# A change to a kernel

A Trainium2 kernel in raw Bass. Each change is traced through the code before it is run; then its result is given, and at the end why.

## The inputs

The reference program's inputs, by name, type and shape:

~~~text
x: float32 [4, 96, 32, 32]
L0_conv_weight: float32 [96, 96, 96]
L0_conv_bias: float32 [96]
L0_conv_mask: float32 [96, 96, 96]
L1_conv_in_proj_w: float32 [384, 96]
L1_conv_conv_w: float32 [192, 1, 3, 3]
L1_conv_conv_b: float32 [192]
L1_conv_x_proj_w: float32 [4, 38, 192]
L1_conv_dt_proj_w: float32 [4, 192, 6]
L1_conv_dt_proj_b: float32 [4, 192]
L1_conv_A_log: float32 [4, 192, 16]
L1_conv_Ds: float32 [4, 192]
L1_conv_ln_g: float32 [192]
L1_conv_ln_b: float32 [192]
L1_conv_c1_w: float32 [384, 192, 1, 1]
L1_conv_c1_b: float32 [384]
L1_conv_bn1_g: float32 [384]
L1_conv_bn1_b: float32 [384]
L1_conv_bn1_m: float32 [384]
L1_conv_bn1_v: float32 [384]
L1_conv_c2_w: float32 [384, 1, 3, 3]
L1_conv_c2_b: float32 [384]
L1_conv_bn2_g: float32 [384]
L1_conv_bn2_b: float32 [384]
L1_conv_bn2_m: float32 [384]
L1_conv_bn2_v: float32 [384]
L1_conv_c3_w: float32 [96, 384, 1, 1]
L1_conv_c3_b: float32 [96]
L1_conv_se1_w: float32 [48, 96]
L1_conv_se1_b: float32 [48]
L1_conv_se2_w: float32 [96, 48]
L1_conv_se2_b: float32 [96]
L2_attn_Wqkv: float32 [96, 288]
L2_attn_bqkv: float32 [288]
L2_attn_Wff: float32 [96, 96]
L2_attn_bff: float32 [96]
L2_ffn_W1: float32 [384, 96]
L2_ffn_b1: float32 [384]
L2_ffn_W2: float32 [96, 384]
L2_ffn_b2: float32 [96]
L3_attn_Wqkv: float32 [96, 288]
L3_attn_bqkv: float32 [288]
L3_attn_Wff: float32 [96, 96]
L3_attn_bff: float32 [96]
L3_ffn_W1: float32 [384, 96]
L3_ffn_b1: float32 [384]
L3_ffn_W2: float32 [96, 384]
L3_ffn_b2: float32 [96]
~~~

## The kernel

This version passes the check below. Parts that the changes do not touch are left out, as marked.

~~~python
from contextlib import ExitStack
import numpy as np
import concourse.bass as bass
from concourse import mybir
ALU = mybir.AluOpType
ACT = mybir.ActivationFunctionType
F32 = mybir.dt.float32
I32 = mybir.dt.int32
BF16 = mybir.dt.bfloat16
F16 = mybir.dt.float16
F8 = mybir.dt.float8e5
AX = mybir.AxisListType.X
NB, C, HW = 4, 96, 32
L = HW * HW
HL = L // 2
PW = HW + 2
E, R, N, K = 192, 6, 16, 4
EB = E - 128
Q = 32
HID = 4 * C
NH, D = 6, C // 6
CH = 128
NCH = L // CH
NT = 6
GN_EPS, LN_EPS, BN_EPS, PHI_EPS = 1e-5, 1e-5, 1e-5, 1e-12
LOG_EXP = "natural_log_exp_and_others"
FLAT = 2.0 ** -26
OFF01 = [[(0, [Q + 4 * t + q] * Q) for q in range(4)] for t in range(8)]
OFF2 = [[(q % 2, [2 * Q + 2 * t + q // 2] * Q) for q in range(4)] for t in range(16)]
DIAG = [[[(j, [Q * j + (r + 4 * t + q) % Q for r in range(Q)]) for q in range(4)] for t in range(5)] for j in range(3)]
PAIRS = [(OFF01[t], 0, 1, t) for t in range(8)] + [(OFF2[t], 3, 2, 8 + t) for t in range(16)] \
    + [(DIAG[j][t], j, j, 24 + t) for j in range(3) for t in range(5)]
NPAIR = len(PAIRS)
NSEL = 29
REPLICA = [[0, 0, 0, 0], [1, 1, 1, 1], [2, 2, 2, 2], [0, 1, 0, 1]]
def pair_index():
# ... lines 37 to 40 left out
    for t, (rows, _, _, _) in enumerate(PAIRS):
        for q, (blk, ds) in enumerate(rows):
            for r in range(Q):
                a, b = Q * blk + r, ds[r]
                c[Q * q + r, t], d[Q * q + r, t] = a, b
                key = (min(a, b), max(a, b))
                if key not in seen:
                    seen.add(key)
# ... lines 49 to 51 left out
COLS = {}
NCOL = 0
for _name, _n in (("conv_w", 18), ("conv_b", 2), ("ln_g", 2), ("ln_b", 2), ("dt_b", 6), ("Ds", 8), ("c1_b", 3),
                  ("bn1_g", 3), ("bn1_b", 3), ("bn1_m", 3), ("bn1_v", 3), ("c2_w", 27), ("c2_b", 3), ("bn2_g", 3),
                  ("bn2_b", 3), ("bn2_m", 3), ("bn2_v", 3), ("c3_b", 1), ("se1_b", 1), ("se2_b", 1), ("bias0", 1),
# ... lines 57 to 60 left out
WEIGHTS = [
# ... lines 62 to 67 left out
    ("w_qkv3", (C, 3 * C), F32), ("w_ff3", (C, C), F32), ("b_kv3", (1, 2 * 2 * C), F32),
    ("w_1_3", (C, HID), F32), ("w_2_3", (128, 3 * C), F32),
]
CONSTS = [
    ("k_sel", (C, NSEL * 128), F32), ("k_rep", (C, 4 * 128), F32), ("k_grp", (C, C), F32), ("k_one", (128, 128), F32),
    ("k_id", (128, 128), F32), ("k_tri", (128, 128), F32), ("k_fold", (128, 64), F32), ("k_head", (C, C), F32),
    ("k_use", (128, 2 * NPAIR), F32),
]
EVENTS = """setup_w setup_dma pair_dma x_in out_dma setup pair_sym pad_zero
 g0_sum g0_mean g0_nm g0_sq g0_var g0_ve g0_rs g0_xn g1_sum g1_mean g1_nm g1_sq g1_var g1_ve g1_rs g1_xn
 pooled rep_mm rep_hi rep_sb rep_split pair_bc pair_pp pair_mm l0_out
 inproj xi_pad z_sb conv xi_sig xi_done xs_pool xs_act proj proj_act proj_dve
 dt_mm dt_x dt_nabs dt_u dt_w dt_t dt_t2 dt_pool dt_v dec_max dec_tr flag
 f_tr f_vt f_g f_gm f_h f_hs f_y f_yo path_dve
 s_sel s_bc s_act s_step s_pre s_out setup_act c_rows xb_free
 comb fold ys lm_mean lm_xc lm_sq lm_var lm_rs lm_u c1_mm c1_act c2_dve c2_act c3_mm t3 se1 se1_r se2 se2_e l1_out
 a2_mean a2_xc a2_sq a2_var a2_rs a2_xn kv2 q2 kvs2 vk2 vkm2 m12 m1s2 att2 ao2
 b2_mean b2_xc b2_sq b2_var b2_rs b2_xn up2 up16_2 up8_2 dn2 dn16_2 fo2
 a3_mean a3_xc a3_sq a3_var a3_rs a3_xn kv3 q3 kvs3 vk3 vkm3 m13 m1s3 att3 ao3
 b3_mean b3_xc b3_sq b3_var b3_rs b3_xn up3 up16_3 up8_3 dn3 dn16_3 fo3
 dve_own act_own pool_own""".split()
ACT_OWN, DVE_OWN = 20, 109
SETUP = 16 * (len([n for n, _, _ in WEIGHTS if not n.startswith("pair")]) + len(CONSTS))
def hybrid_kernel(nc, x_dram, out_dram, w, k):
    with ExitStack() as ctx:
        def sb(name, shape, dt=F32):
            return ctx.enter_context(nc.sbuf_tensor(name, shape, dt))
        ev = {n: ctx.enter_context(nc.semaphore(n)) for n in EVENTS}
        pa = ctx.enter_context(nc.psum_tensor("pa", [128, L], F32))
        pb = ctx.enter_context(nc.psum_tensor("pb", [128, L], F32))
        pc = ctx.enter_context(nc.psum_tensor("pc", [128, L], F32))
        px = ctx.enter_context(nc.psum_tensor("px", [128, L], F32))
        ps3 = [pa, pb, pc]
        W = {n: sb(n, [shape[0], shape[1]]) for n, shape, _ in WEIGHTS
             if not n.startswith("pair") and not n.startswith("w_1_") and not n.startswith("w_2_")
             and not n.startswith("b_kv")}
        KC = {n: sb(n, [shape[0], shape[1]], BF16 if n == "k_sel" else dt) for n, shape, dt in CONSTS}
        bkv = {2: sb("bkv2", [128, 4 * C]), 3: sb("bkv3", [128, 4 * C])}
        w1q = {2: sb("w1q2", [C, HID], F8), 3: sb("w1q3", [C, HID], F8)}
        w2q = {2: sb("w2q2", [128, 3 * C], F8), 3: sb("w2q3", [128, 3 * C], F8)}
        wsym = sb("wsym", [128, NPAIR * C])
        cols = W["cols"]
        derived = sb("derived", [128, 64])
        tiny = sb("tiny", [128, 64])
        b8 = sb("b8", [128, 8], F8)
        ssum = sb("ssum", [128, 16])
        flag_f = sb("flag_f", [1, 8])
        flag_i = sb("flag_i", [1, 8], I32)
        x0 = sb("x0", [C, L])
        pad0 = sb("pad0", [C, PW * PW])
        rep = sb("rep", [128, 4 * L])
        pooled = sb("pooled", [C, L])
        split = sb("split", [C, 3 * L], BF16)
        pp = sb("pp", [128, 2 * HL])
        xa = sb("xa", [C, L])
        xb = sb("xb", [C, L])
        z = sb("z", [128, 2 * L])
        V = sb("V", [128, NT * L])
        Y = sb("Y", [128, NT * L])
        T = sb("T", [128, 2 * L])
        TMP = sb("TMP", [128, 9 * L])
        def wait_alone(engine, sem, value):
            with engine.register() as reg:
                engine.reg_mov(reg, value)
                engine.wait_ge(ev["setup"], 1)
                engine.wait_ge(sem, reg)
        def row(buf, i, rows=128):
            return buf[0:rows, i * L:(i + 1) * L]
        def col(name, i=0, rows=128, base=0):
            o = COLS[name] + i
            return cols[base:base + rows, o:o + 1]
        def img(ap):
            return ap.rearrange("p (h w) -> p h w", w=HW)
        def c_dir(d, c):
            return c_rows[d][:, c * CH:(c + 1) * CH]
        c_rows = [xb, row(TMP, 4), row(TMP, 7), row(TMP, 8)]
        def flip_img(ap):
            return ap.rearrange("p (w h) -> p h w", h=HW)
        D_S1, D_B1, D_S2, D_B2, D_DSA, D_DSB, D_NSE2, D_B1Q, D_B2Q, D_EPS, D_SIG, D_AMAX = 0, 3, 6, 9, 12, 13, 14, 15, 21, 23, 24, 25
        D_ONE = 31
        D_TMP = 32
        def dcol(i, rows=128):
            return derived[0:rows, i:i + 1]
        pads1 = TMP[:, 0:2 * PW * PW].rearrange("p (t h w) -> p t h w", t=2, w=PW)
        pads2 = TMP[:, 0:3 * PW * PW].rearrange("p (t h w) -> p t h w", t=3, w=PW)
        PAD3 = 3 * PW * PW
        small = sb("small", [C, 2 * C])
        vk_sb, m1_sb = small[:, 0:C], small[:, C:2 * C]
        x8 = row(V, 2, C).bitcast(F8)[:, 0:L]
        h16 = [row(Y, m).bitcast(F16)[:, 0:L] for m in range(3)]
        hb = [row(V, 3 + m).bitcast(F16)[:, 0:L] for m in range(3)]
        h8 = [row(Y, 3 + m).bitcast(F8)[:, 0:L] for m in range(3)]
# ... lines 160 to 183 left out
        def _(pe):
            mm = nc.tensor.matmul
            def group_norm(g, s):
                pe.wait_ge(ev[g + "_sum"], s + 1)
                mm(px[0:C, 0:1], KC["k_grp"][:, :], tiny[0:C, 0:1], start=True, stop=True).then_inc(ev[g + "_mean"], 1)
                pe.wait_ge(ev[g + "_sq"], s + 1)
                mm(px[0:C, 1:2], KC["k_grp"][:, :], tiny[0:C, 2:3], start=True, stop=True).then_inc(ev[g + "_var"], 1)
            def layer_norm(g, s, x, sq, ready):
                pe.wait_ge(ev[ready], s + 1)
                for h in range(2):
                    last = mm(pa[0:C, h * HL:(h + 1) * HL], KC["k_one"][0:C, 0:C], x[:, h * HL:(h + 1) * HL], start=True, stop=True)
                last.then_inc(ev[g + "_mean"], 1)
                pe.wait_ge(ev[g + "_sq"], s + 1)
                for h in range(2):
                    last = mm(pb[0:C, h * HL:(h + 1) * HL], KC["k_one"][0:C, 0:C], sq[:, h * HL:(h + 1) * HL], start=True, stop=True)
                last.then_inc(ev[g + "_var"], 1)
# ... lines 200 to 226 left out
            def layer1_in(s):
# ... lines 228 to 237 left out
                for t in range(2):
                    for h in range(2):
                        cs = slice(h * HL, (h + 1) * HL)
                        mm(ps3[t][:, cs], W["w_xp"][:, t * 128:(t + 1) * 128], xiA[:, cs], start=True, stop=False)
                        last = mm(ps3[t][:, cs], W["w_xp"][0:EB, 256 + t * 128:256 + (t + 1) * 128], xiB[:, cs],
                                  start=False, stop=True)
                    last.then_inc(ev["proj"], 1)
                pe.wait_ge(ev["proj_act"], s * 4 + 4)
                pe.wait_ge(ev["proj_dve"], s * 4 + 4)
                for j in range(NT):
                    if j >= 3:
                        pe.wait_ge(ev["dt_x"], s * NT + j - 2)
                    p = ps3[j % 3]
                    for h in range(2):
                        cs = slice(h * HL, (h + 1) * HL)
                        if j < K:
                            last = mm(p[:, cs], W["w_dt"][Q * j:Q * j + Q, 0:128], T[Q * j:Q * j + Q, cs], start=True, stop=True)
                        else:
                            for b in range(2):
                                d = 2 * (j - K) + b
                                last = mm(p[64 * b:64 * b + 64, cs], W["w_dt"][Q * d:Q * d + Q, 128:E],
                                          T[Q * d:Q * d + Q, cs], start=True, stop=True)
                    last.then_inc(ev["dt_mm"], 1)
                pe.wait_ge(ev["dec_max"], s + 1)
                pe.transpose(pa[0:1, 0:128], tiny[:, 8:9], KC["k_id"][:, :]).then_inc(ev["dec_tr"], 1)
            def flat_scan(s):
                vt = [TMP[:, i * 896:(i + 1) * 896] for i in range(2)]
                gt = [TMP[:, 1792 + i * 512:1792 + (i + 1) * 512] for i in range(2)]
                hs = [TMP[:, 2816 + i * E:2816 + (i + 1) * E] for i in range(2)]
                def turn(c):
                    cs = slice(c * CH, (c + 1) * CH)
                    if c:
                        pe.wait_ge(ev["f_vt"], s * NCH + c)
                    for j in range(NT):
                        pe.transpose(pa[:, j * 128:(j + 1) * 128], V[:, j * L + c * CH:j * L + (c + 1) * CH], KC["k_id"][:, :])
                    pe.transpose(pa[:, 768:896], T[:, cs], KC["k_id"][:, :]).then_inc(ev["f_tr"], 1)
                    if c:
                        pe.wait_ge(ev["f_gm"], s * NCH + c)
                    for d in range(K):
                        last = mm(pb[:, d * 128:(d + 1) * 128], T[0:(128 if d else C), cs], c_dir(d, c), start=True, stop=True)
                    last.then_inc(ev["f_g"], 1)
                pe.wait_ge(ev["c_rows"], s * 8 + 8)
                turn(0)
                for c in range(NCH):
                    v, g, hb = vt[c % 2], gt[c % 2], hs[(c + 1) % 2]
                    if c + 1 < NCH:
                        turn(c + 1)
                    pe.wait_ge(ev["f_vt"], s * NCH + c + 1)
                    if c:
                        pe.wait_ge(ev["f_hs"], s * NCH + c)
                    for d in range(K):
                        o = HL + 0
                        mm(pb[Q * d:Q * d + Q, o:o + 128], v[:, 768 + Q * d:768 + Q * d + Q], v[:, d * 128:(d + 1) * 128],
                           start=True, stop=True)
                        b0 = (K + d // 2) * 128 + 64 * (d % 2)
                        last = mm(pb[Q * d:Q * d + Q, o + 128:o + E], v[:, 768 + Q * d:768 + Q * d + Q], v[:, b0:b0 + 64],
                                  start=True, stop=True)
                    last.then_inc(ev["f_h"], 1)
                    pe.wait_ge(ev["f_gm"], s * NCH + c + 1)
                    if c:
                        pe.wait_ge(ev["f_yo"], s * NCH + c)
                    for d in range(K):
                        gd = g[:, d * 128:(d + 1) * 128]
                        mm(pc[:, d * 128:(d + 1) * 128], v[:, d * 128:(d + 1) * 128], gd, start=True, stop=(c == 0))
                        if c:
                            mm(pc[:, d * 128:(d + 1) * 128], hb[0:(128 if d else C), 0:128], c_dir(d, c), start=False, stop=True)
                        j, b = K + d // 2, d % 2
                        dst = pc[64 * b:64 * b + 64, j * 128:(j + 1) * 128]
                        last = mm(dst, v[:, j * 128 + 64 * b:j * 128 + 64 * b + 64], gd, start=True, stop=(c == 0))
                        if c:
                            last = mm(dst, hb[0:(128 if d else C), 128:E], c_dir(d, c), start=False, stop=True)
                    last.then_inc(ev["f_y"], 1)
            def full_scan(s):
                for j in range(NT):
                    with pe.Fori(0, N) as n:
                        at = s * NT * N + j * N + n
                        pe.wait_ge(ev["s_sel"], at + 1)
                        for i, p in enumerate((pa, pb)):
                            for h in range(2):
                                last = mm(p[:, h * HL:(h + 1) * HL], TMP[:, 7 * L:7 * L + 128],
                                          T[:, i * L + h * HL:i * L + (h + 1) * HL], start=True, stop=True)
                        last.then_inc(ev["s_bc"], 1)
            def layer1_out(s):
# ... lines 321 to 338 left out
                for m in range(3):
                    for h in range(2):
                        cs = slice(h * HL, (h + 1) * HL)
                        mm(ps3[m][:, cs], W["w_c1"][:, m * 128:(m + 1) * 128], row(V, 0)[:, cs], start=True, stop=False)
                        last = mm(ps3[m][:, cs], W["w_c1"][0:EB, 384 + m * 128:384 + (m + 1) * 128], row(V, 1, EB)[:, cs],
                                  start=False, stop=True)
                    last.then_inc(ev["c1_mm"], 1)
# ... lines 346 to 377 left out
            def feed_forward(i, s, x, ready):
# ... lines 379 to 381 left out
                for m in range(3):
                    for h in range(2):
                        last = mm(ps3[m][:, h * HL:(h + 1) * HL], w1q[i][:, m * 128:(m + 1) * 128], x8[:, h * HL:(h + 1) * HL],
                                  start=True, stop=True)
                    last.then_inc(ev[f"up{i}"], 1)
# ... lines 387 to 394 left out
            with pe.Fori(0, NB) as s:
                layer0(s)
                layer1_in(s)
                wait_alone(pe, ev["flag"], s + 1)
                flat = pe.value_load(flag_i[0:1, 0:1], min_val=0, max_val=1)
                with pe.If(flat):
# ... lines 401 to 412 left out
        def _(act):
            fn = nc.scalar.activation
            own = Chain(act, ev["act_own"], ACT_OWN, wait_alone)
            def group_norm(g, s, x, junk):
                act.wait_ge(ev[g + "_nm"], s + 1)
                fn(junk, x, ACT.Square, bias=tiny[0:C, 1:2], accum_out=tiny[0:C, 2:3]).then_inc(ev[g + "_sq"], 1)
                act.wait_ge(ev[g + "_ve"], s + 1)
                own(fn(tiny[0:C, 4:5], tiny[0:C, 3:4], ACT.Ln), s)
                fn(tiny[0:C, 4:5], tiny[0:C, 4:5], ACT.Exp, scale=-0.5).then_inc(ev[g + "_rs"], 1)
            def inverse_root(g, s, rows, var, scale):
                act.wait_ge(ev[g + "_var"], s + 1)
                own(fn(row(Y, 4, rows), var, ACT.Ln, scale=scale, bias=dcol(D_EPS, rows)), s)
                own(fn(row(Y, 4, rows), row(Y, 4, rows), ACT.Exp, scale=-0.5), s)
                fn(row(Y, 5, rows), row(Y, 4, rows), ACT.Square).then_inc(ev[g + "_rs"], 1)
            def layer_norm(g, s):
                act.wait_ge(ev[g + "_xc"], s + 1)
                fn(row(V, 1, C), row(V, 0, C), ACT.Square).then_inc(ev[g + "_sq"], 1)
                inverse_root(g, s, C, pb[0:C, :], -1.0)
            def layer0(s):
                act.wait_ge(ev["x_in"], s * 16 + 16)
                group_norm("g0", s, x0[:, :], pooled[:, :])
                for j in range(4):
                    act.wait_ge(ev["rep_mm"], s * 4 + j + 1)
                    fn(row(rep, j), px[:, :], ACT.Copy).then_inc(ev["rep_sb"], 1)
                    if j < 3:
                        act.wait_ge(ev["rep_sb"], s * 4 + j + 1)
                        fn(split[:, j * L:(j + 1) * L], rep[0:C, j * L:(j + 1) * L], ACT.Copy).then_inc(ev["rep_hi"], 1)
            def layer1_in(s):
# ... lines 441 to 448 left out
                for i in range(2):
                    act.wait_ge(ev["conv"], s * 2 + i + 1)
                    fn(row(TMP, 6 + i), row(TMP, 3 + 2 * i), ACT.Sigmoid, bias=col("conv_b", i)).then_inc(ev["xi_sig"], 1)
                nc.scalar.preload_act_table_set(LOG_EXP)
                act.wait_ge(ev["xi_done"], s * 2 + 2)
                lo, hi = TMP[0:64, 4 * L:5 * L], TMP[64:128, 4 * L:5 * L]
                fn(V[0:64, 4 * L:5 * L], lo, ACT.Copy).then_inc(ev["xs_act"], 1)
                fn(V[64:128, 4 * L:5 * L], hi[:, ::-1], ACT.Copy).then_inc(ev["xs_act"], 1)
                fn(flip_img(V[0:64, 5 * L:6 * L]), img(lo), ACT.Copy).then_inc(ev["xs_act"], 1)
                fn(flip_img(V[64:128, 5 * L:6 * L])[:, ::-1, ::-1], img(hi), ACT.Copy).then_inc(ev["xs_act"], 1)
                for d in range(K):
                    act.wait_ge(ev["proj"], s * 2 + 1)
                    to_order(fn_copy, T[Q * d:Q * d + Q, 0:L], pa[Q * d:Q * d + Q, :], d).then_inc(ev["proj_act"], 1)
                dt_in(0, s)
                for j in range(NT):
                    if j + 1 < NT:
                        dt_in(j + 1, s)
                    act.wait_ge(ev["dt_nabs"], s * NT + j + 1)
                    own(fn(row(TMP, 2 + j % 2), row(TMP, 2 + j % 2), ACT.Exp), s)
                    fn(row(Y, j), row(TMP, 2 + j % 2), ACT.Ln, bias=one_col, accum_out=ssum[:, j:j + 1]).then_inc(ev["dt_u"], 1)
            def dt_in(j, s):
                act.wait_ge(ev["dt_mm"], s * NT + j + 1)
                if j >= 2:
                    act.wait_ge(ev["dt_t2"], s * NT + j - 1)
                fn(row(TMP, j % 2), ps3[j % 3][:, :], ACT.Identity, bias=col("dt_b", j)).then_inc(ev["dt_x"], 1)
            def fn_copy(out, in_):
                return fn(out, in_, ACT.Copy)
            def flat_scan(s):
                def out(c):
                    act.wait_ge(ev["f_y"], s * NCH + c + 1)
                    fn(Y[:, :].rearrange("p (j l) -> p j l", j=NT)[:, :, c * CH:(c + 1) * CH],
                       pc[:, 0:NT * CH].rearrange("p (j l) -> p j l", j=NT), ACT.Copy).then_inc(ev["f_yo"], 1)
                for c in range(NCH):
                    act.wait_ge(ev["f_tr"], s * NCH + c + 1)
                    if c >= 2:
                        act.wait_ge(ev["f_y"], s * NCH + c - 1)
                    fn(TMP[:, (c % 2) * 896:(c % 2 + 1) * 896], pa[:, 0:896], ACT.Copy).then_inc(ev["f_vt"], 1)
                    if c:
                        out(c - 1)
                out(NCH - 1)
            def full_scan(s):
                for j in range(NT):
                    with act.Fori(0, N) as n:
                        at = s * NT * N + j * N + n
                        act.wait_ge(ev["s_sel"], at + 1)
                        fn(row(TMP, 1), row(Y, j), ACT.Exp, scale=tiny[:, 12:13])
                        fn(row(TMP, 2), row(TMP, 0), ACT.Sigmoid, scale=tiny[:, 12:13], bias=dcol(D_SIG)).then_inc(ev["s_act"], 1)
                nc.scalar.preload_act_table_set(LOG_EXP)
            def layer1_out(s):
# ... lines 498 to 502 left out
                for m in range(3):
                    act.wait_ge(ev["c1_mm"], s * 3 + m + 1)
                    fn(pads2[:, m, 1:1 + HW, 1:1 + HW], img(ps3[m][:, :]), ACT.Relu, scale=dcol(D_S1 + m), bias=dcol(D_B1 + m)) \
                        .then_inc(ev["c1_act"], 1)
                for m in range(3):
                    act.wait_ge(ev["c2_dve"], s * 3 + m + 1)
                    fn(row(Y, m), row(TMP, 4 + m), ACT.Relu, scale=dcol(D_S2 + m), bias=dcol(D_B2 + m)).then_inc(ev["c2_act"], 1)
                act.wait_ge(ev["c3_mm"], s + 1)
                fn(row(V, 2, C), pa[0:C, :], ACT.Identity, bias=col("c3_b", 0, C), accum_out=tiny[0:C, 9:10]).then_inc(ev["t3"], 1)
                act.wait_ge(ev["se1"], s + 1)
                fn(tiny[0:48, 10:11], pb[0:48, 0:1], ACT.Relu, scale=1.0 / L, bias=col("se1_b", 0, 48)).then_inc(ev["se1_r"], 1)
                act.wait_ge(ev["se2"], s + 1)
                fn(tiny[0:C, 11:12], pb[0:C, HL:HL + 1], ACT.Exp, scale=-1.0, bias=dcol(D_NSE2, C)).then_inc(ev["se2_e"], 1)
            def attention(i, s):
                layer_norm(f"a{i}", s)
                act.wait_ge(ev[f"q{i}"], s + 1)
                own(fn(row(V, 3, C), pc[0:C, :], ACT.Identity, bias=col(f"bq{i}", 0, C)), s)
                act.wait_ge(ev[f"m1{i}"], s + 1)
                fn(m1_sb, pb[0:C, 0:C], ACT.Copy).then_inc(ev[f"m1s{i}"], 1)
            def feed_forward(i, s):
                layer_norm(f"b{i}", s)
                for m in range(3):
                    act.wait_ge(ev[f"up{i}"], s * 3 + m + 1)
                    fn(h16[m], ps3[m][:, :], ACT.Copy).then_inc(ev[f"up16_{i}"], 1)
                act.wait_ge(ev[f"dn{i}"], s + 1)
                fn(y16, pa[0:C, :], ACT.Copy).then_inc(ev[f"dn16_{i}"], 1)
            one_col = dcol(D_ONE)
            act.wait_ge(ev["setup_dma"], 1)
            nc.scalar.preload_act_table_set(LOG_EXP)
            own.k0(fn(derived[:, D_TMP + 6:D_TMP + 12], derived[:, D_TMP:D_TMP + 6], ACT.Ln))
            fn(derived[:, D_TMP + 6:D_TMP + 12], derived[:, D_TMP + 6:D_TMP + 12], ACT.Exp, scale=-0.5).then_inc(ev["setup_act"], 1)
            act.wait_ge(ev["setup"], 1)
            with act.Fori(0, NB) as s:
                own.start()
                layer0(s)
                layer1_in(s)
                wait_alone(act, ev["flag"], s + 1)
                flat = act.value_load(flag_i[0:1, 0:1], min_val=0, max_val=1)
                with act.If(flat):
                    flat_scan(s)
                    act.sem_inc(ev["s_act"], NT * N)
                with act.Else():
# ... lines 545 to 553 left out
        def _(dve):
            v = nc.vector
            own = Chain(dve, ev["dve_own"], DVE_OWN, wait_alone)
            mul, add, sub = ALU.mult, ALU.add, ALU.subtract
            def newton(g, s, out, first, square, value):
                own(v.tensor_tensor(square, square, value, mul), s)
                own(v.tensor_scalar(square, square, -0.5, 1.5, mul, add), s)
                own(v.tensor_tensor(out, first, square, mul), s)
            def group_norm(g, s, x, out, scale):
                v.reduce_sum(tiny[0:C, 0:1], x, AX).then_inc(ev[g + "_sum"], 1)
                dve.wait_ge(ev[g + "_mean"], s + 1)
# ... lines 565 to 569 left out
                newton(g, s, tiny[0:C, 6:7], tiny[0:C, 4:5], tiny[0:C, 5:6], tiny[0:C, 3:4])
                if scale != 1.0:
                    own(v.tensor_scalar(tiny[0:C, 6:7], tiny[0:C, 6:7], scale, None, mul), s)
                v.tensor_scalar(out, x, tiny[0:C, 1:2], tiny[0:C, 6:7], add, mul).then_inc(ev[g + "_xn"], 1)
                dve.wait_ge(ev[g + "_xn"], s + 1)
            def layer_norm(g, s, x, out):
                dve.wait_ge(ev[g + "_mean"], s + 1)
                v.tensor_tensor(row(V, 0, C), x, pa[0:C, :], add).then_inc(ev[g + "_xc"], 1)
                dve.wait_ge(ev[g + "_rs"], s + 1)
                sq = row(Y, 5, C)
                own(v.scalar_tensor_tensor(sq, pb[0:C, :], LN_EPS, sq, sub, mul), s)
                own(v.tensor_scalar(sq, sq, 0.5, 1.5, mul, add), s)
                own(v.tensor_tensor(sq, sq, row(Y, 4, C), mul), s, out.dtype == F8)
                if out.dtype == F8:
                    v.tensor_tensor(out, row(V, 0, C), sq, mul, saturate=False).then_inc(ev[g + "_xn"], 1)
                else:
                    v.tensor_tensor(out, row(V, 0, C), sq, mul).then_inc(ev[g + "_xn"], 1)
            def layer0(s):
# ... lines 588 to 597 left out
                for j in range(3):
                    dve.wait_ge(ev["rep_hi"], s * 3 + j + 1)
                    r, sp = pp[0:C, 0:L], split[:, j * L:(j + 1) * L]
                    own(v.tensor_tensor(r, row(rep, j, C), sp, sub), s)
                    own(v.tensor_copy(sp[Q:2 * Q, :], r[Q:2 * Q, :]), s)
                    own(v.tensor_copy(sp[2 * Q:C, :], r[2 * Q:C, :]), s)
                    v.tensor_tensor(sp[2 * Q:C, :], r[2 * Q:C, :], sp[2 * Q:C, :], sub).then_inc(ev["rep_split"], 1)
                    dve.wait_ge(ev["rep_split"], s * 3 + j + 1)
                dve.wait_ge(ev["rep_sb"], s * 4 + 4)
                for h in range(2):
# ... lines 608 to 616 left out
                    cs = slice(h * HL, (h + 1) * HL)
                    v.scalar_tensor_tensor(xa[:, cs], px[0:C, 0:HL], col("bias0", 0, C), x0[:, cs], add, add) \
                        .then_inc(ev["l0_out"], 1)
                dve.wait_ge(ev["l0_out"], s * 2 + 2)
            def depthwise(s, acc, pad, w, done):
                for t in range(9):
                    src = pad[:, t // 3:t // 3 + HW, t % 3:t % 3 + HW]
                    if t == 0:
                        ins = v.tensor_scalar(img(acc), src, col(*w(t)), None, mul)
                    else:
                        ins = v.scalar_tensor_tensor(img(acc), src, col(*w(t)), img(acc), mul, add)
                    if t < 8:
                        own(ins, s)
                ins.then_inc(ev[done], 1)
            def layer1_in(s):
                group_norm("g1", s, xa[:, :], row(TMP, 8, C), 1.0)
                for i in range(2):
                    dve.wait_ge(ev["xi_pad"], s * 2 + i + 1)
                    depthwise(s, row(TMP, 3 + 2 * i), pads1[:, i], lambda t, i=i: ("conv_w", 9 * i + t), "conv")
                for i in range(2):
                    dve.wait_ge(ev["xi_sig"], s * 2 + i + 1)
                    v.scalar_tensor_tensor(row(V, 0) if i == 0 else row(TMP, 4), row(TMP, 3 + 2 * i), col("conv_b", i),
                                           row(TMP, 6 + i), add, mul).then_inc(ev["xi_done"], 1)
                dve.wait_ge(ev["proj"], s * 2 + 2)
                for d in range(K):
                    to_order(v.tensor_copy, T[Q * d:Q * d + Q, L:2 * L], pb[Q * d:Q * d + Q, :], d).then_inc(ev["proj_dve"], 1)
                for j in range(NT + 1):
                    if j < NT:
                        x, u, t = row(TMP, j % 2), row(TMP, 2 + j % 2), row(TMP, 5 + j % 2)
                        dve.wait_ge(ev["dt_x"], s * NT + j + 1)
                        v.scalar_tensor_tensor(u, x, -1.0, x, mul, ALU.min).then_inc(ev["dt_nabs"], 1)
                        dve.wait_ge(ev["dt_u"], s * NT + j + 1)
                        if j >= 2:
                            dve.wait_ge(ev["dt_pool"], s * NT + j - 1)
                        own(v.tensor_scalar(t, u, 1.0, -1.0, add, add), s)
                        own(v.tensor_tensor(t, u, t, sub), s)
                        v.scalar_tensor_tensor(t, x, 0.0, t, ALU.max, add, accum_out=ssum[:, 6 + j:7 + j]).then_inc(ev["dt_t2"], 1)
                    if j:
                        dve.wait_ge(ev["dt_pool"], s * NT + j)
                        if j == 1:
                            dve.wait_ge(ev["xs_pool"], s * 3 + 3)
                            dve.wait_ge(ev["proj"], s * 2 + 2)
                            dve.wait_ge(ev["xs_act"], s * 4 + 4)
                        v.tensor_tensor(row(V, j - 1), row(V, j - 1), row(Y, j - 1), mul).then_inc(ev["dt_v"], 1)
                dve.wait_ge(ev["dt_t2"], s * NT + NT)
                own(v.tensor_tensor(ssum[:, 0:NT], ssum[:, 0:NT], ssum[:, NT:2 * NT], add), s)
                own(v.tensor_tensor(ssum[:, 0:NT], ssum[:, 0:NT], derived[:, D_AMAX:D_AMAX + NT], mul), s)
                v.reduce_max(tiny[:, 8:9], ssum[:, 0:NT], AX).then_inc(ev["dec_max"], 1)
                dve.wait_ge(ev["dec_tr"], s + 1)
                own(v.reduce_max(flag_f[0:1, 0:1], pa[0:1, 0:128], AX), s)
                own(v.tensor_scalar(flag_f[0:1, 1:2], flag_f[0:1, 0:1], FLAT, None, ALU.is_lt), s)
                v.tensor_copy(flag_i[0:1, 0:1], flag_f[0:1, 1:2]).then_inc(ev["flag"], 1)
            def flat_scan(s):
                tri = KC["k_tri"]
                mask = tri[:, :].rearrange("p (a l) -> p a l", a=1).broadcast_to([128, K, 128])
                hs = [TMP[:, 2816 + i * E:2816 + (i + 1) * E] for i in range(2)]
                for c in range(NCH):
                    g = TMP[:, 1792 + (c % 2) * 512:1792 + (c % 2 + 1) * 512]
                    dve.wait_ge(ev["f_g"], s * NCH + c + 1)
                    if c >= 2:
                        dve.wait_ge(ev["f_y"], s * NCH + c - 1)
                    v.tensor_tensor(g.rearrange("p (a l) -> p a l", a=K), pb[:, 0:HL].rearrange("p (a l) -> p a l", a=K), mask, mul) \
                        .then_inc(ev["f_gm"], 1)
                    dve.wait_ge(ev["f_h"], s * NCH + c + 1)
                    if c:
                        dve.wait_ge(ev["f_hs"], s * NCH + c)
                        if c >= 2:
                            dve.wait_ge(ev["f_y"], s * NCH + c)
                        v.tensor_tensor(hs[c % 2], hs[(c + 1) % 2], pb[:, HL:HL + E], add).then_inc(ev["f_hs"], 1)
                    else:
                        v.tensor_copy(hs[0], pb[:, HL:HL + E]).then_inc(ev["f_hs"], 1)
            def full_scan(s):
                S, a, q, g, h, acc = (row(TMP, i) for i in range(6))
                ident = KC["k_id"]
                dve.wait_ge(ev["c_rows"], s * 8 + 8)
                for j in range(NT):
                    pre = (s * NT + j) * 3
                    v.memset(row(TMP, 6), 0.0).then_inc(ev["s_pre"], 1)
                    v.memset(acc, 0.0).then_inc(ev["s_pre"], 1)
                    dve.wait_ge(ev["s_pre"], pre + 2)
                    v.tensor_tensor_scan(S, row(Y, j), row(TMP, 6), 0.0, add, add).then_inc(ev["s_pre"], 1)
                    wait_alone(dve, ev["s_pre"], pre + 3)
                    with dve.Fori(0, N) as n:
                        at = s * NT * N + j * N + n
                        for b in range(2):
                            d = j if j < K else 2 * (j - K) + b
                            v.tensor_copy(TMP[:, 7 * L + 64 * b:7 * L + 64 * b + 64],
                                          ident[:, bass.ds(n + Q * d, 1)].broadcast_to([128, 64]))
# ... lines 705 to 720 left out
            def layer1_out(s):
# ... lines 722 to 728 left out
                v.tensor_tensor(img(tB[64:128, :]), img(y[4][64:128, :])[:, ::-1, ::-1], flip_img(y[5][64:128, :])[:, ::-1, ::-1], add) \
                    .then_inc(ev["comb"], 1)
                v.scalar_tensor_tensor(ysA, t1, dcol(D_DSA), t2, add, add)
                dve.wait_ge(ev["fold"], s + 1)
                v.tensor_scalar(ysB[0:EB, :], pa[0:EB, :], dcol(D_DSB, EB), None, add).then_inc(ev["ys"], 1)
                dve.wait_ge(ev["ys"], s + 1)
                xcA, xcB = row(Y, 0), row(Y, 1, EB)
# ... lines 736 to 741 left out
                newton("lm", s, sq, rs, sq, t1)
                own(v.scalar_tensor_tensor(xcA, xcA, col("ln_g", 0), sq, mul, mul), s)
                own(v.scalar_tensor_tensor(xcB, xcB, col("ln_g", 1, EB), sq[0:EB, :], mul, mul), s)
                dve.wait_ge(ev["z_sb"], s * 2 + 2)
                v.scalar_tensor_tensor(row(V, 0), xcA, col("ln_b", 0), row(z, 0), add, mul)
                v.scalar_tensor_tensor(row(V, 1, EB), xcB, col("ln_b", 1, EB), row(z, 1, EB), add, mul).then_inc(ev["lm_u"], 1)
                for m in range(3):
                    dve.wait_ge(ev["c1_act"], s * 3 + m + 1)
# ... lines 750 to 757 left out
            def attention(i, s):
                layer_norm(f"a{i}", s, xb[:, :], row(V, 2, C))
                dve.wait_ge(ev[f"kv{i}"], s + 1)
                bias = bkv[i][:, :].rearrange("p (a n) -> p a n", a=1).broadcast_to([128, 2, 4 * C])
                for h, p in enumerate((pa, pb)):
                    last = v.tensor_tensor(Y[:, h * 8 * C:(h + 1) * 8 * C].rearrange("p (b n) -> p b n", b=2),
                                           p[:, :].rearrange("p (b n) -> p b n", b=2)[:, :, 0:4 * C], bias, add)
                last.then_inc(ev[f"kvs{i}"], 1)
                dve.wait_ge(ev[f"vk{i}"], s + 1)
                v.tensor_tensor(vk_sb, pa[0:C, 0:C], KC["k_head"][:, :], mul).then_inc(ev[f"vkm{i}"], 1)
                dve.wait_ge(ev[f"att{i}"], s + 1)
                v.scalar_tensor_tensor(xa[:, :], pc[0:C, :], col(f"bff{i}", 0, C), xb[:, :], add, add).then_inc(ev[f"ao{i}"], 1)
                dve.wait_ge(ev[f"ao{i}"], s + 1)
            def feed_forward(i, s):
                layer_norm(f"b{i}", s, xa[:, :], x8)
                for m in range(3):
                    dve.wait_ge(ev[f"up16_{i}"], s * 3 + m + 1)
                    own(v.tensor_scalar(hb[m], h16[m], dcol(D_B1Q + 3 * (i - 2) + m), 0.0, add, ALU.max), s, True)
                    v.tensor_copy(h8[m], hb[m], saturate=False).then_inc(ev[f"up8_{i}"], 1)
                dve.wait_ge(ev[f"dn16_{i}"], s + 1)
                own(v.tensor_scalar(yb16, y16, dcol(D_B2Q + i - 2, C), None, add), s)
                v.tensor_tensor(xb[:, :], xa[:, :], yb16, add).then_inc(ev[f"fo{i}"], 1)
                dve.wait_ge(ev[f"fo{i}"], s + 1)
# ... lines 781 to 794 left out
            for i, (sc, bi) in enumerate(((D_S1, D_B1), (D_S2, D_B2))):
                def three(n):
                    return cols[:, COLS[n]:COLS[n] + 3]
                o(v.tensor_tensor(derived[:, sc:sc + 3], three(f"bn{i + 1}_g"), r[:, 3 * i:3 * i + 3], mul))
                o(v.tensor_tensor(derived[:, bi:bi + 3], three(f"c{i + 1}_b"), three(f"bn{i + 1}_m"), sub))
                o(v.tensor_tensor(derived[:, bi:bi + 3], derived[:, bi:bi + 3], derived[:, sc:sc + 3], mul))
                o(v.tensor_tensor(derived[:, bi:bi + 3], derived[:, bi:bi + 3], three(f"bn{i + 1}_b"), add))
            o(v.reduce_sum(dcol(D_DSA), cols[:, COLS["Ds"]:COLS["Ds"] + K], AX))
            o(v.reduce_sum(dcol(D_DSB, EB), cols[0:EB, COLS["Ds"] + K:COLS["Ds"] + 2 * K], AX))
            o(v.tensor_scalar(dcol(D_NSE2), col("se2_b"), -1.0, None, mul))
            n = COLS["A_log"]
            absA = TMP[:, 8 * L:8 * L + NT * N]
            o(v.scalar_tensor_tensor(absA, cols[:, n:n + NT * N], -1.0, cols[:, n:n + NT * N], mul, ALU.max))
            o(v.reduce_max(derived[:, D_AMAX:D_AMAX + NT], absA.rearrange("p (j n) -> p j n", j=NT), AX))
            for i in (2, 3):
                o(v.tensor_copy(b8[:, 0:3], cols[:, COLS[f"b1_{i}"]:COLS[f"b1_{i}"] + 3], saturate=False))
                o(v.tensor_copy(derived[:, D_B1Q + 3 * (i - 2):D_B1Q + 3 * (i - 1)], b8[:, 0:3]))
                o(v.tensor_copy(b8[:, 4:5], col(f"b2_{i}"), saturate=False))
                o(v.tensor_copy(dcol(D_B2Q + i - 2), b8[:, 4:5]))
                o(v.tensor_copy(w1q[i][:, :], xa[:, (i - 2) * HID:(i - 1) * HID], saturate=False))
                o(v.tensor_copy(w2q[i][:, :], z[:, (i - 2) * 3 * C:(i - 1) * 3 * C], saturate=False))
# ... lines 816 to 827 left out
            with dve.Fori(0, NB) as s:
                own.start()
                layer0(s)
                layer1_in(s)
                wait_alone(dve, ev["flag"], s + 1)
                flat = dve.value_load(flag_i[0:1, 0:1], min_val=0, max_val=1)
                with dve.If(flat):
# ... lines 835 to 849 left out
        def _(pool):
            g = nc.gpsimd
            pool.wait_ge(ev["setup"], 1)
            with pool.Fori(0, NB) as s:
                g.memset(TMP[:, 0:2 * PW * PW], 0.0).then_inc(ev["pad_zero"], 1)
                wait_alone(pool, ev["inproj"], s * 4 + 4)
                g.memset(c_rows[3], 0.0).then_inc(ev["c_rows"], 1)
                wait_alone(pool, ev["xb_free"], s + 1)
                g.memset(c_rows[0][:, :], 0.0).then_inc(ev["c_rows"], 1)
                wait_alone(pool, ev["xi_done"], s * 2 + 1)
                src = row(V, 0)
                g.tensor_copy(row(V, 1), src[:, ::-1]).then_inc(ev["xs_pool"], 1)
                g.tensor_copy(flip_img(row(V, 2)), img(src)).then_inc(ev["xs_pool"], 1)
                g.tensor_copy(flip_img(row(V, 3))[:, ::-1, ::-1], img(src)).then_inc(ev["xs_pool"], 1)
                wait_alone(pool, ev["xi_done"], s * 2 + 2)
                g.memset(c_rows[2], 0.0).then_inc(ev["c_rows"], 1)
                wait_alone(pool, ev["xs_act"], s * 4 + 4)
                wait_alone(pool, ev["proj"], s * 2 + 2)
                g.memset(c_rows[1], 0.0).then_inc(ev["c_rows"], 1)
                wait_alone(pool, ev["proj_dve"], s * 4 + 4)
                wait_alone(pool, ev["c_rows"], s * 8 + 4)
                for d in range(K):
                    r = slice(Q * d, Q * d + Q)
                    g.tensor_copy(c_rows[d][r, :], T[r, L:2 * L]).then_inc(ev["c_rows"], 1)
                wait_alone(pool, ev["c_rows"], s * 8 + 8)
                for j in range(NT):
                    pool.wait_ge(ev["dt_t2"], s * NT + j + 1)
                    g.tensor_tensor(row(Y, j), row(Y, j), row(TMP, 5 + j % 2), ALU.add).then_inc(ev["dt_pool"], 1)
                wait_alone(pool, ev["comb"], s + 1)
                g.memset(TMP[:, 0:PAD3], 0.0).then_inc(ev["pad_zero"], 1)
                wait_alone(pool, ev["c2_act"], s * 3 + 3)
class Chain:
    def __init__(self, engine, sem, per, wait_alone):
        self.engine, self.sem, self.per, self.wait_alone, self.k, self.base = engine, sem, per, wait_alone, 0, 0
    def k0(self, ins):
        ins.then_inc(self.sem, 1)
        self.base += 1
        self.engine.wait_ge(self.sem, self.base)
    def start(self):
        self.k = 0
    def __call__(self, ins, s, alone=False):
        ins.then_inc(self.sem, 1)
        self.k += 1
        wait = self.wait_alone if alone else type(self.engine).wait_ge
        wait(self.engine, self.sem, s * self.per + (self.base + self.k))
    def end(self):
        assert self.k == self.per, (self.k, self.per)
def to_order(copy, out, src, d):
    if d == 0:
        return copy(out, src)
    if d == 1:
        return copy(out, src[:, ::-1])
    dst = out.rearrange("p (w h) -> p h w", h=HW)
    return copy(dst if d == 2 else dst[:, ::-1, ::-1], src.rearrange("p (h w) -> p h w", w=HW))
def build(nc):
    x = nc.dram_tensor("x_dram", (NB, C, L), F32, kind="ExternalInput").ap()
    w = {n: nc.dram_tensor(n + "_dram", shape, dt, kind="ExternalInput").ap() for n, shape, dt in WEIGHTS}
    k = {n: nc.dram_tensor(n + "_dram", shape, dt, kind="ExternalInput").ap() for n, shape, dt in CONSTS}
    out = nc.dram_tensor("out_dram", (NB, C, L), F32, kind="ExternalOutput").ap()
    hybrid_kernel(nc, x, out, w, k)
def constants():
# ... lines 911 to 922 left out
    return {
# ... lines 924 to 929 left out
        "k_fold": np.tile(np.eye(64, dtype=f), (2, 1)),
# ... lines 931 to 933 left out
def layout(i):
# ... lines 935 to 937 left out
    def put(name, a, at=0, base=0):
        a = np.asarray(a, f).reshape(a.shape[0], -1)
        o = COLS[name] + at
        cols[base:base + a.shape[0], o:o + a.shape[1]] = a
    def put_ab(name, a, n=1):
        put(name, a[:128])
        for b in (0, 64):
            put(name, a[128:], n, b)
    def put_m(name, a, n=1):
        for m in range(3):
            put(name, a[128 * m:128 * (m + 1)], n * m)
# ... lines 949 to 954 left out
    for j in range(NT):
        if j < K:
            put("dt_b", dtb[j, :128], j)
            put("A_log", alog[j, :128], N * j)
        else:
            for b in range(2):
                put("dt_b", dtb[2 * (j - K) + b, 128:], j, 64 * b)
                put("A_log", alog[2 * (j - K) + b, 128:], N * j, 64 * b)
    for c in (1, 2):
# ... lines 964 to 971 left out
    for l in (2, 3):
# ... lines 973 to 978 left out
        out[f"b_kv{l}"] = np.tile(i[f"L{l}_attn_bqkv"][C:], 2)[None]
# ... lines 980 to 1005 left out
def kernel(**inputs):
    import concourse.bacc as bacc
    from concourse.bass_utils import run_bass_kernel_spmd
    inputs = {n: np.asarray(a) for n, a in inputs.items()}
    nc = bacc.Bacc("TRN2", target_bir_lowering=False, num_devices=1)
    build(nc)
    arrays = {"x": inputs["x"].reshape(NB, C, L), **layout(inputs), **constants()}
    arrays = {n + "_dram": np.ascontiguousarray(a) for n, a in arrays.items()}
    r = run_bass_kernel_spmd(nc, [arrays], core_ids=[0])
    return r.results[0]["out_dram"].reshape(NB, C, HW, HW)
~~~

## The check

Each version is built for the chip and then run in the instruction-level simulator with its race detector on. The run must end, and the outputs must be finite and agree with the reference within bounds. A version can fail by a data race, a semaphore race, a deadlock, NaN or inf, wrong values, a read of memory that it has not written, or a refusal by the build. The simulator fills memory that was never written with NaN and refuses most reads of bytes that still belong to an earlier tile.

## Change 1, to the kernel above

~~~diff
--- before.py
+++ after.py
@@ -77,7 +77,7 @@
  g0_sum g0_mean g0_nm g0_sq g0_var g0_ve g0_rs g0_xn g1_sum g1_mean g1_nm g1_sq g1_var g1_ve g1_rs g1_xn
  pooled rep_mm rep_hi rep_sb rep_split pair_bc pair_pp pair_mm l0_out
  inproj xi_pad z_sb conv xi_sig xi_done xs_pool xs_act proj proj_act proj_dve
- dt_mm dt_x dt_nabs dt_u dt_w dt_t dt_t2 dt_pool dt_v dec_max dec_tr flag
+ dt_mm dt_x dt_abs dt_u dt_t2 dt_y dt_v dec_max dec_tr flag
  f_tr f_vt f_g f_gm f_h f_hs f_y f_yo path_dve
  s_sel s_bc s_act s_step s_pre s_out setup_act c_rows xb_free
  comb fold ys lm_mean lm_xc lm_sq lm_var lm_rs lm_u c1_mm c1_act c2_dve c2_act c3_mm t3 se1 se1_r se2 se2_e l1_out
@@ -86,7 +86,7 @@
  a3_mean a3_xc a3_sq a3_var a3_rs a3_xn kv3 q3 kvs3 vk3 vkm3 m13 m1s3 att3 ao3
  b3_mean b3_xc b3_sq b3_var b3_rs b3_xn up3 up16_3 up8_3 dn3 dn16_3 fo3
  dve_own act_own pool_own""".split()
-ACT_OWN, DVE_OWN = 20, 109
+ACT_OWN, DVE_OWN = 20, 108
 SETUP = 16 * (len([n for n, _, _ in WEIGHTS if not n.startswith("pair")]) + len(CONSTS))
 def hybrid_kernel(nc, x_dram, out_dram, w, k):
     with ExitStack() as ctx:
@@ -110,7 +110,7 @@
         derived = sb("derived", [128, 64])
         tiny = sb("tiny", [128, 64])
         b8 = sb("b8", [128, 8], F8)
-        ssum = sb("ssum", [128, 16])
+        ssum = sb("ssum", [128, 8])
         flag_f = sb("flag_f", [1, 8])
         flag_i = sb("flag_i", [1, 8], I32)
         x0 = sb("x0", [C, L])
@@ -144,7 +144,7 @@
         def flip_img(ap):
             return ap.rearrange("p (w h) -> p h w", h=HW)
         D_S1, D_B1, D_S2, D_B2, D_DSA, D_DSB, D_NSE2, D_B1Q, D_B2Q, D_EPS, D_SIG, D_AMAX = 0, 3, 6, 9, 12, 13, 14, 15, 21, 23, 24, 25
-        D_ONE = 31
+        D_ONE, D_LN1 = 31, 50
         D_TMP = 32
         def dcol(i, rows=128):
             return derived[0:rows, i:i + 1]
@@ -277,6 +277,7 @@
                         last = mm(pb[:, d * 128:(d + 1) * 128], T[0:(128 if d else C), cs], c_dir(d, c), start=True, stop=True)
                     last.then_inc(ev["f_g"], 1)
                 pe.wait_ge(ev["c_rows"], s * 8 + 8)
+                pe.wait_ge(ev["dt_v"], s * NT + NT)
                 turn(0)
                 for c in range(NCH):
                     v, g, hb = vt[c % 2], gt[c % 2], hs[(c + 1) % 2]
@@ -459,18 +460,16 @@
                 for d in range(K):
                     act.wait_ge(ev["proj"], s * 2 + 1)
                     to_order(fn_copy, T[Q * d:Q * d + Q, 0:L], pa[Q * d:Q * d + Q, :], d).then_inc(ev["proj_act"], 1)
-                dt_in(0, s)
                 for j in range(NT):
-                    if j + 1 < NT:
-                        dt_in(j + 1, s)
-                    act.wait_ge(ev["dt_nabs"], s * NT + j + 1)
-                    own(fn(row(TMP, 2 + j % 2), row(TMP, 2 + j % 2), ACT.Exp), s)
-                    fn(row(Y, j), row(TMP, 2 + j % 2), ACT.Ln, bias=one_col, accum_out=ssum[:, j:j + 1]).then_inc(ev["dt_u"], 1)
-            def dt_in(j, s):
-                act.wait_ge(ev["dt_mm"], s * NT + j + 1)
-                if j >= 2:
-                    act.wait_ge(ev["dt_t2"], s * NT + j - 1)
-                fn(row(TMP, j % 2), ps3[j % 3][:, :], ACT.Identity, bias=col("dt_b", j)).then_inc(ev["dt_x"], 1)
+                    act.wait_ge(ev["dt_mm"], s * NT + j + 1)
+                    if j >= 2:
+                        act.wait_ge(ev["dt_t2"], s * NT + j - 1)
+                    u = row(TMP, 2 + j % 2)
+                    fn(u, ps3[j % 3][:, :], ACT.Abs, bias=col("dt_b", j)).then_inc(ev["dt_abs"], 1)
+                    fn(row(TMP, j % 2), ps3[j % 3][:, :], ACT.Identity, bias=col("dt_b", j)).then_inc(ev["dt_x"], 1)
+                    act.wait_ge(ev["dt_abs"], s * NT + j + 1)
+                    own(fn(u, u, ACT.Exp, scale=-1.0), s)
+                    fn(row(Y, j), u, ACT.Ln, bias=one_col).then_inc(ev["dt_u"], 1)
             def fn_copy(out, in_):
                 return fn(out, in_, ACT.Copy)
             def flat_scan(s):
@@ -529,6 +528,7 @@
             one_col = dcol(D_ONE)
             act.wait_ge(ev["setup_dma"], 1)
             nc.scalar.preload_act_table_set(LOG_EXP)
+            fn(dcol(D_LN1), one_col, ACT.Ln)
             own.k0(fn(derived[:, D_TMP + 6:D_TMP + 12], derived[:, D_TMP:D_TMP + 6], ACT.Ln))
             fn(derived[:, D_TMP + 6:D_TMP + 12], derived[:, D_TMP + 6:D_TMP + 12], ACT.Exp, scale=-0.5).then_inc(ev["setup_act"], 1)
             act.wait_ge(ev["setup"], 1)
@@ -640,26 +640,18 @@
                 dve.wait_ge(ev["proj"], s * 2 + 2)
                 for d in range(K):
                     to_order(v.tensor_copy, T[Q * d:Q * d + Q, L:2 * L], pb[Q * d:Q * d + Q, :], d).then_inc(ev["proj_dve"], 1)
-                for j in range(NT + 1):
-                    if j < NT:
-                        x, u, t = row(TMP, j % 2), row(TMP, 2 + j % 2), row(TMP, 5 + j % 2)
-                        dve.wait_ge(ev["dt_x"], s * NT + j + 1)
-                        v.scalar_tensor_tensor(u, x, -1.0, x, mul, ALU.min).then_inc(ev["dt_nabs"], 1)
-                        dve.wait_ge(ev["dt_u"], s * NT + j + 1)
-                        if j >= 2:
-                            dve.wait_ge(ev["dt_pool"], s * NT + j - 1)
-                        own(v.tensor_scalar(t, u, 1.0, -1.0, add, add), s)
-                        own(v.tensor_tensor(t, u, t, sub), s)
-                        v.scalar_tensor_tensor(t, x, 0.0, t, ALU.max, add, accum_out=ssum[:, 6 + j:7 + j]).then_inc(ev["dt_t2"], 1)
-                    if j:
-                        dve.wait_ge(ev["dt_pool"], s * NT + j)
-                        if j == 1:
-                            dve.wait_ge(ev["xs_pool"], s * 3 + 3)
-                            dve.wait_ge(ev["proj"], s * 2 + 2)
-                            dve.wait_ge(ev["xs_act"], s * 4 + 4)
-                        v.tensor_tensor(row(V, j - 1), row(V, j - 1), row(Y, j - 1), mul).then_inc(ev["dt_v"], 1)
-                dve.wait_ge(ev["dt_t2"], s * NT + NT)
-                own(v.tensor_tensor(ssum[:, 0:NT], ssum[:, 0:NT], ssum[:, NT:2 * NT], add), s)
+                for j in range(NT):
+                    x, u, t = row(TMP, j % 2), row(TMP, 2 + j % 2), row(TMP, 5 + j % 2)
+                    dve.wait_ge(ev["dt_u"], s * NT + j + 1)
+                    if j >= 2:
+                        dve.wait_ge(ev["dt_y"], s * NT + j - 1)
+                    own(v.tensor_scalar(t, u, 1.0, -1.0, add, add), s)
+                    own(v.tensor_tensor(t, u, t, sub), s)
+                    v.scalar_tensor_tensor(t, x, 0.0, t, ALU.max, add).then_inc(ev["dt_t2"], 1)
+                    dve.wait_ge(ev["dt_t2"], s * NT + j + 1)
+                    v.scalar_tensor_tensor(row(Y, j), row(Y, j), dcol(D_LN1), t, sub, add, accum_out=ssum[:, j:j + 1]) \
+                        .then_inc(ev["dt_y"], 1)
+                dve.wait_ge(ev["dt_y"], s * NT + NT)
                 own(v.tensor_tensor(ssum[:, 0:NT], ssum[:, 0:NT], derived[:, D_AMAX:D_AMAX + NT], mul), s)
                 v.reduce_max(tiny[:, 8:9], ssum[:, 0:NT], AX).then_inc(ev["dec_max"], 1)
                 dve.wait_ge(ev["dec_tr"], s + 1)
@@ -689,6 +681,7 @@
                 S, a, q, g, h, acc = (row(TMP, i) for i in range(6))
                 ident = KC["k_id"]
                 dve.wait_ge(ev["c_rows"], s * 8 + 8)
+                dve.wait_ge(ev["dt_v"], s * NT + NT)
                 for j in range(NT):
                     pre = (s * NT + j) * 3
                     v.memset(row(TMP, 6), 0.0).then_inc(ev["s_pre"], 1)
@@ -873,8 +866,8 @@
                     g.tensor_copy(c_rows[d][r, :], T[r, L:2 * L]).then_inc(ev["c_rows"], 1)
                 wait_alone(pool, ev["c_rows"], s * 8 + 8)
                 for j in range(NT):
-                    pool.wait_ge(ev["dt_t2"], s * NT + j + 1)
-                    g.tensor_tensor(row(Y, j), row(Y, j), row(TMP, 5 + j % 2), ALU.add).then_inc(ev["dt_pool"], 1)
+                    pool.wait_ge(ev["dt_y"], s * NT + j + 1)
+                    g.tensor_tensor(row(V, j), row(V, j), row(Y, j), ALU.mult).then_inc(ev["dt_v"], 1)
                 wait_alone(pool, ev["comb"], s + 1)
                 g.memset(TMP[:, 0:PAD3], 0.0).then_inc(ev["pad_zero"], 1)
                 wait_alone(pool, ev["c2_act"], s * 3 + 3)
~~~

### Trace

1. The hunks in order.
 - EVENTS: `dt_nabs dt_w dt_t dt_pool` go; `dt_abs` and `dt_y` come; `dt_v` stays.
 - `DVE_OWN` 109 → 108.
 - `ssum` 16 → 8 columns.
 - `D_LN1 = 50` in `derived`.
 - PE `flat_scan`: a wait on `dt_v`.
 - ACT `layer1_in`: Abs from PSUM into TMP rows 2/3, Identity into rows 0/1, Exp with scale -1, Ln without an accumulator; `dt_in` is gone.
 - ACT setup: `fn(dcol(D_LN1), one_col, ACT.Ln)`.
 - DVE `layer1_in`: no min op, no V multiply; it now writes Y[j] and the sum.
 - DVE `full_scan`: a wait on `dt_v`.
 - Pool: V[j] *= Y[j], waiting on `dt_y` and incrementing `dt_v`.

2. Chain counts. The old DVE loop had two `own` calls per j (12), then the ssum add, the ssum mul, and the flag calls. The new one keeps 12 and drops the ssum add: 109 - 1 = 108. ACT keeps one `own` (Exp) per j, so 20 holds. The setup Ln increments nothing, so `base` is unchanged.

3. Space and indices. `ssum[:, j:j + 1]` reaches column 5, and `ssum[:, 0:NT]` reads 0 to 5, inside 8. Column 50 is inside 64. Printed temporaries are D_TMP..D_TMP+12, columns 32 to 43. The remaining use of D_TMP is in lines left out and is not decided here.

4. Does ACT overwrite live bytes at j=0 and j=1? Abs at j=0 writes TMP row 2, elements 2048 to 3071. pads1 ends at 2*34*34 = 2312 and overlaps it. The DVE readers are the depthwise passes, and ACT has waited for `conv` at s*2+2. Identity writes row 0, also pads1, under the same wait. At j=1 Abs writes row 3, the first convolution's result, read by the Sigmoid on ACT and by the `xi_done` op on DVE. `act.wait_ge(ev["xi_done"], s * 2 + 2)` closes it.

5. ACT order inside a turn. Exp reads u from Abs: `act.wait_ge(ev["dt_abs"], s * NT + j + 1)` stands between. Ln reads u from Exp: the `own` wait stands between. Abs and Identity both only read `ps3[j % 3]` on one engine, so no collision between them arises.

6. DVE no longer waits on `dt_x`, yet reads x. Is Identity finished when `dt_u` arrives? The order on ACT is Abs, Identity, Exp, Ln, and Ln carries `dt_u`. The Trainium skill's PSUM page gives the ScalarE queue as strict FIFO and says engine-attached updates fire on completion. Exp's `own` wait also stands after Identity. So `dt_u` >= s*6+j+1 follows Identity j.

7. Reuse of x and u. ACT at j=2 waits `dt_t2` >= s*6+1, which DVE raises on `v.scalar_tensor_tensor(t, x, 0.0, t, ALU.max, add)` at j=0. That op reads x, and the two u readers precede it with `own` waits. At j=5 the wait is s*6+4, turn 3, the same row parity. Rows 0..3 are safe on a middle trip and the last.

8. Reuse of PSUM. PE at j=3 writes pa after `dt_x` >= s*6+1. Identity 0 carries it and Abs 0 is before it on the FIFO, so both pa reads are done. j=4 and j=5 repeat this for pb and pc. The `dec_tr` transpose into pa follows `dec_max`, which follows `dt_y` at s*6+6, and so Ln 5 and every PSUM read. No bank is shared by PE and ACT at once.

9. DVE rows 5 and 6. At j=0, t is row 5: read earlier by the Sigmoid (`xi_sig` waited) and by DVE itself. Row 6 was read by DVE's `xi_done` op. At j=2 row 5 is rewritten after `dt_y` >= s*6+1, the only later reader of turn 0's t. Pool no longer reads t.

10. The new Y write. Ln j writes Y[j]; DVE has `dt_u`. t is finished by `dve.wait_ge(ev["dt_t2"], s * NT + j + 1)`. The operation is (Y - ln1) + t, with t = max(x,0) + (u - ((1+u)-1)). With u = exp(-|x|) that is softplus plus the same correction as before, less the table's value at 1. At u below half an ulp of 1, Ln yields that table value, it cancels, and u remains. The accumulator sums exactly that, so the FLAT test still measures the sum of dt. The scalar is a [128,1] fp32 SBUF operand starting at partition 0 like the others; legal.

11. Is Abs valid in the active set? The Trainium skill's ScalarE page says cheap functions such as abs, identity and copy are in every set. The bias is applied before the function, so it is |p + dt_b|, as wanted. No set switch occurs.

12. Pool's multiply: who wrote V[j]? V0 is DVE's; Pool waited `xi_done`. PE's proj matmuls may read it, and `wait_alone(pool, ev["proj"], s * 2 + 2)` precedes. V1 to V3 are Pool's own copies. A GPSIMD read after its own write needs a wait or an explicit drain; `wait_alone(pool, ev["c_rows"], s * 8 + 8)` waits for later Pool instructions, whose completion covers each core's earlier copies. The reversals run along the free axis, so no other core's partitions are involved. V4 and V5 are ACT's, closed by the Pool wait on `xs_act`. The waits removed from DVE are thus all present on Pool. Y[j] comes by `dt_y`. All operands are SBUF fp32, legal for GPSIMD.

13. Who reads V or overwrites Y afterwards? Flat path: PE transposes V only after `pe.wait_ge(ev["dt_v"], s * NT + NT)`. ACT overwrites Y in `out` after `f_y`, which PE raises after that wait, so Pool's Y reads are finished. DVE's later TMP writes hang on `f_g`, from PE too. Full path: DVE waits on `dt_v` before its first op; ACT's part waits for `s_sel` and its printed ops only read Y. Its inner lines are partly left out.

14. Deadlock and counts. Pool's loop starts after eight `c_rows` increments, none of which depends on dt work. DVE turns do not depend on Pool, so the flag arrives regardless. Each `dt_v` wait needs six increments, and Pool gives six per s. `dt_y`, `dt_abs` and `dt_v` each have one incrementing engine. No cycle appears.

15. The setup Ln. It reads `one_col`, derived column 31, after `act.wait_ge(ev["setup_dma"], 1)`. Formerly column 31 was first read on ACT after `setup`. Is it written before `setup_dma` is raised? The memset and that increment are in lines left out, so this cannot be settled. The output is read by DVE after setup, and `setup_act`, raised by a later ACT instruction, covers it if DVE waits on it, as it must to read r.

16. Weighing. Every printed access closes. The riskiest new access is Pool's read-modify-write of V, closed by the `xs_act`, `proj` and `c_rows` waits ahead and by `dt_v` behind. The residual risk is column 31's write order against `setup_dma`, which would show as a race or as a read of memory that it has not written; no printed line establishes it. The forecast is a pass.

Verdict before the run: it passes the check (chance of passing: 77 in 100).

### Result

The version passed the check.

## Why change 1 passed

A near version failed with a data race:

~~~text
RaceCondition: Single-core race (core 0)
WRITE(TMP) without proper synchronization with prior op READ(TMP) which is DVE instruction #182, but this WRITE is only synchronized with DVE instructions through #181.
[cut]
~~~

From that version to this one:

~~~diff
--- before.py
+++ after.py
@@ -642,6 +642,8 @@
                     to_order(v.tensor_copy, T[Q * d:Q * d + Q, L:2 * L], pb[Q * d:Q * d + Q, :], d).then_inc(ev["proj_dve"], 1)
                 for j in range(NT):
-                    x, u, t = row(TMP, j % 2), row(TMP, 2 + j % 2), row(TMP, 5)
+                    x, u, t = row(TMP, j % 2), row(TMP, 2 + j % 2), row(TMP, 5 + j % 2)
                     dve.wait_ge(ev["dt_u"], s * NT + j + 1)
+                    if j >= 2:
+                        dve.wait_ge(ev["dt_y"], s * NT + j - 1)
                     own(v.tensor_scalar(t, u, 1.0, -1.0, add, add), s)
                     own(v.tensor_tensor(t, u, t, sub), s)
~~~

The tightest place is the scratch row `t`. The rewritten DVE loop now reads it last in its own final op, `v.scalar_tensor_tensor(row(Y, j), row(Y, j), dcol(D_LN1), t, sub, add, ...)`, which raises `dt_y`. The next writer is `own(v.tensor_scalar(t, u, 1.0, -1.0, add, add), s)`.

With `row(TMP, 5 + j % 2)`, turn j+1 writes the other row. Turn j+2 returns to the first row after `dve.wait_ge(ev["dt_y"], s * NT + j - 1)`: at j=2 the wait is s*6+1 (turn 0's read done), at j=5 it is s*6+4 (turn 3's).

The near version had one row 5 and no `dt_y` wait inside the loop. Turn j's `dt_t2` op was waited for, its `dt_y` op was not, and the next turn wrote row 5. That fits the message: a WRITE(TMP) synchronized through DVE #181, while READ(TMP) #182 is open. Likely #181 is the `dt_t2` op, #182 the `dt_y` op and the writer the next `tensor_scalar`; the message does not name the writer.

The rule follows from the message read together with the repair: even on one engine, a compute instruction's write after an earlier compute instruction's read needs a wait that covers that read, or an explicit drain. Whether the near version would go wrong on a chip is not run; the Trainium skill measures same-engine read-after-write, not this order.

The trace in hindsight. Step 9 decided it: "At j=2 row 5 is rewritten after `dt_y` >= s*6+1" closes the pair of accesses, the `dt_y` op's read of `t` and the next write of that row, that the near version left open from one turn to the next. Step 12 has one false sentence, "The waits removed from DVE are thus all present on Pool": the removed `xs_pool` wait at s*3+3 has no counterpart there; as that step says earlier, the later `c_rows` waits cover Pool's own copies. Steps 3, 13 and 15 touched left-out lines: the other `D_TMP` uses, part of `full_scan`, and the write of column 31 before `setup_dma`. On the paths that the run took, the pass settles these doubts for the simulator, not for the chip.

To carry over. When a change moves the last read of a scratch row onto the engine that rewrites it, check that a wait or an explicit drain ahead of the rewrite covers that last reader, not only the op before it, and that a wait's count matches the row's rotation.
